# A change to a kernel

A Trainium2 kernel in raw Bass. Each change is traced through the code before it is run; then its result is given, and at the end why.

## The inputs

From the reference program:

~~~python
kernel_name = 'mk_xattn_ffn_d1_seqx_r4_45d182'
~~~

The reference program's inputs, by name, type and shape:

~~~text
x: float32 [32, 128, 256]
ctx_2048: float32 [32, 128, 512]
mask_BxS2_fk1: float32 [32, 128]
L0_xattn_W_src: float32 [512, 512]
L0_xattn_b_src: float32 [512]
L0_xattn_W_tgt: float32 [256, 256]
L0_xattn_b_tgt: float32 [256]
L0_xattn_W_out: float32 [256, 512]
L0_xattn_b_out: float32 [256]
L0_ffn_w1_w: float32 [1024, 256]
L0_ffn_w1_s: float32 [1024]
L0_ffn_w2_w: float32 [1024, 256]
L0_ffn_w2_s: float32 [1024]
L0_ffn_h1_w: float32 [1024, 1024]
L0_ffn_h1_s: float32 [1024]
L0_ffn_h2_w: float32 [1024, 1024]
L0_ffn_h2_s: float32 [1024]
L0_ffn_w3_w: float32 [256, 1024]
L0_ffn_w3_s: float32 [256]
~~~

## The kernel

This version passes the check below. Parts that the changes do not touch are left out, as marked.

~~~python
import numpy as np
import concourse.bass as bass
from concourse import mybir
from contextlib import ExitStack
F32, F32R, I32 = mybir.dt.float32, mybir.dt.float32r, mybir.dt.int32
U16, BF16, F16 = mybir.dt.uint16, mybir.dt.bfloat16, mybir.dt.float16
ALU, ACT, AX = mybir.AluOpType, mybir.ActivationFunctionType, mybir.AxisListType
P = 128
B, D, DC, HID = 32, 256, 512, 1024
HEADS, DH = 8, 32
NB = 2
T = NB * P
TILES = B // NB
KD, KC, KH = D // P, DC // P, HID // P
# ... lines 15 to 20 left out
CH = 1024
CHUNKS = 2 * KD + 2 * KH + KH * D // CH
# ... lines 23 to 26 left out
PER = dict(
# ... lines 28 to 33 left out
    o_done=2, x1_ready=2, stats2=4, veps2=2, rstd2=2, xn2_ready=2, x2t_done=2, x2hi_ready=2, x2_ready=2,
    gate_done=4, up_done=4, sil_ready=8, g_ready=8, mid_done=8, gelu_ready=16,
    x2f_ready=2, hi_ready=12, h_ready=12, out_done=2, scaled=1, y_ready=2, stored=16,
)
def program(nc, x, ctxT, mask_row, mask_col, wsT, wvT, wtT, woT, first_rows, second_rows, x_mask_1, w1T, w2T, h1T, h2T,
            w3T, out):
    st = ExitStack()
    with st:
# ... lines 42 to 47 left out
        W1, W1_raw = with_raw("W1", KD, HID)
        W2, W2_raw = with_raw("W2", KD, HID)
# ... lines 50 to 65 left out
        look_out = sb("look_out", [P, 2, CH], BF16)
        xt2 = nc.alloc_sbuf_tensor_at("xt2", [P, ROWS, KD, NB, DH], F32, offset=at_byte)
        x2T = nc.alloc_sbuf_tensor_at("x2T", [P, ROWS, KD, NB, DH], F32, offset=at_byte + CH * 2)
# ... lines 69 to 139 left out
        def gate_banks(q):
            if q % 2:
                return F[0][:], F[1][:]
            return G[0][:].rearrange("p (h t) -> p h t", h=2), G[1][:].rearrange("p (h t) -> p h t", h=2)
# ... lines 144 to 147 left out
        def is_first(f):
            return isinstance(f, int) and f == 0
        def g_pair(f, q):
            if q >= 8 or is_first(f):
                return g[:, q % 2]
            return (gA, gB)[q // 4][:, 2 * (q % 4):2 * (q % 4) + 2, :]
        def silu_pair(f, q):
            return gB[:, 2 * q:2 * q + 2, :] if is_first(f) else g_pair(f, q)
# ... lines 156 to 216 left out
        x2_ready = sem("x2_ready")
# ... lines 218 to 229 left out
        gate_done = sem("gate_done")
        up_done = sem("up_done")
        sil_ready = sem("sil_ready")
        g_ready = sem("g_ready")
# ... lines 234 to 239 left out
        scaled = [sem(f"scaled{j}") for j in range(2)]
# ... lines 241 to 260 left out
        def at(name, tile, k):
            value = tile * PER[name] + k
            return max(value, 0) if isinstance(value, int) else value
        big = ((w1T, W1_raw, W1), (w2T, W2_raw, W2), (h1T, H1_raw, H1), (h2T, H2_raw, H2), (w3T, W3_raw, W3))
        chunks = [(src[:, k:k + CH // W.shape[2], :], raw[:, k:k + CH // W.shape[2], :], W[:, k:k + CH // W.shape[2], :])
                  for src, raw, W in big for k in range(0, W.shape[1], CH // W.shape[2])]
        assert len(chunks) == CHUNKS
# ... lines 268 to 274 left out
        def wait_ctx(engine, a):
# ... lines 276 to 278 left out
            elif isinstance(a, int) and a == 1:
# ... lines 280 to 282 left out
        def wait_mrow(engine, a):
            if isinstance(a, int) and a == 0:
                engine.wait_ge(firsts_loaded, 16)
            elif isinstance(a, int) and a == 1:
# ... lines 287 to 289 left out
        def high_halves(W):
            return W[:].rearrange("p k m -> p (k m)").bitcast(BF16).rearrange("p (k m two) -> p k m two", k=W.shape[1], two=2)[:, :, :, 1]
        def low_halves(n):
            return chunks[n][1].bitcast(U16).rearrange("p k (m two) -> p (k m) two", two=2)[:, :, 0]
        block = st.enter_context(nc.Block())
        @block.sync
        def _(sp):
# ... lines 297 to 332 left out
            def turn_x2(a):
# ... lines 334 to 337 left out
                sp.wait_ge(x2_ready, at("x2_ready", a - 1, 2))
                sp.wait_ge(up_done, at("up_done", a - 1, 4))
# ... lines 340 to 353 left out
            def tile(f, a, m):
# ... lines 355 to 367 left out
                if is_first(f):
# ... lines 369 to 372 left out
            def load_chunks(ns):
                for n in ns:
                    src, raw, _ = chunks[n]
# ... lines 376 to 401 left out
            with sp.Else():
                sp.wait_ge(chunk_cast, EARLY)
                for src, raw, _ in big[:2]:
# ... lines 405 to 410 left out
            with sp.Else():
                sp.wait_ge(chunk_cast, EARLY + KH)
                sp.wait_ge(up_done, at("up_done", 0, 4))
                sp.wait_ge(raw_loaded, 32)
                for src, raw, _ in big[:3]:
                    sp.dma_start(raw[:], src).then_inc(raw_loaded, 16)
                sp.wait_ge(chunk_cast, CHUNKS)
                for src, raw, _ in big[3:]:
# ... lines 419 to 429 left out
        def _(pe):
            mm = nc.tensor.matmul
            def transposes_x(a):
# ... lines 433 to 435 left out
                elif not isinstance(a, int) or a > 1:
                    pe.wait_ge(sil_ready, at("sil_ready", a - 2, KH - 2))
# ... lines 438 to 442 left out
            def project_k_0(ks):
                for k in ks:
# ... lines 445 to 449 left out
            def project_k(a, c):
# ... lines 451 to 453 left out
                elif not isinstance(a, int) or a > 1:
                    pe.wait_ge(g_ready, at("g_ready", a - 2, KH - 2))
# ... lines 456 to 459 left out
            def project_q(a, cs=range(KD), ks=range(KD)):
                by_dma = not isinstance(a, int) or a > 2
                if by_dma:
                    pe.wait_ge(xT_loaded, at("xT_loaded", a - 3, 64))
                    pe.wait_ge(sil_ready, at("sil_ready", a - 2, KH - 2))
# ... lines 465 to 469 left out
                for c in cs:
                    to = q_part(a, c)
                    for k in ks:
# ... lines 473 to 479 left out
                if cs[-1] == KD - 1 and ks[-1] == KD - 1:
                    ins.then_inc(q_done, 1)
            def project_v(a, js=range(NB)):
# ... lines 483 to 486 left out
                elif not isinstance(a, int) or a > 1:
# ... lines 488 to 494 left out
            def scores(a):
                pe.wait_ge(masked, at("masked", a - 1, 2))
                if isinstance(a, int) and a == 1:
                    pe.wait_ge(x2_ready, at("x2_ready", 0, 2))
                    pe.wait_ge(x2f_ready, at("x2f_ready", 0, 2))
                    pe.wait_ge(qT_ready, at("qT_ready", 1, 2))
                for c in range(KD):
                    pe.wait_ge(kT_ready, at("kT_ready", a, c + 1))
                    pe.wait_ge(qT_ready, at("qT_ready", a, c + 1))
                    for j in range(NB):
                        for r in range(ROWS):
                            rows = slice(r * DH, (r + 1) * DH)
# ... lines 507 to 509 left out
            def transpose_p_0(j, halves):
                for half in halves:
# ... lines 512 to 514 left out
                    else:
                        pe.wait_ge(v_ready, at("v_ready", 0, 2))
                        pe.wait_ge(ptV_ready, 1)
                        if half == 0:
# ... lines 519 to 521 left out
                    for c in range(KD):
                        for r in (2 * half, 2 * half + 1):
                            ins = nc.tensor.transpose(p_banks[j][c][:, r * P:(r + 1) * P], pr[j][:, r, c, :], ident[:])
                        if half == 1:
                            ins.then_inc(pt_done, 1)
            def attend_0(j):
                pe.wait_ge(v_ready, at("v_ready", 0, 2))
                pe.wait_ge(ptA_ready, j + 1)
                pe.wait_ge(ptV_ready, j + 1)
                for c in range(KD):
                    for r in range(ROWS):
                        h = c * ROWS + r
                        ins = mm(tail_banks[j][r * DH:(r + 1) * DH, c * P:(c + 1) * P], v[:, j, h * DH:(h + 1) * DH],
                                 pr[j][:, r, c, :], start=True, stop=True)
                ins.then_inc(av_done, 1)
            def out_proj_x_0(j):
                pe.wait_ge(xnO_ready, at("xnO_ready", 0, 1))
                pe.wait_ge(wo_loaded, 16)
                if j == 0:
                    pe.wait_ge(qT_ready, at("qT_ready", 0, 2))
                else:
                    pe.wait_ge(ptA_ready, 1)
                for k in range(KD):
                    mm(o_banks[j][:, 0:D], xnO[:, k, j * P:(j + 1) * P], WO[:, k, :], start=k == 0, stop=False)
            def out_proj_u_0(j):
                pe.wait_ge(upd_ready, at("upd_ready", 0, j + 1))
                for k in range(KD):
                    ins = mm(o_banks[j][:, 0:D], upd[:, j, k, :], WO[:, KD + k, :], start=False, stop=k == KD - 1)
                ins.then_inc(o_done, 1)
            def transpose_x2_0(j):
                pe.wait_ge(xn2_ready, at("xn2_ready", 0, j + 1))
                for c in range(KD):
                    ins = nc.tensor.transpose(tail_banks[j][:, c * P:(c + 1) * P], xn2[:, j, c * P:(c + 1) * P], ident[:])
                ins.then_inc(x2t_done, 1)
            def attend(a):
                pe.wait_ge(v_ready, at("v_ready", a, 2))
                if isinstance(a, int) and a in (1, TILES - 1):
                    pe.wait_ge(gelu_ready, at("gelu_ready", a - 1, 6))
                else:
                    pe.wait_ge(qT_ready, at("qT_ready", a + 1, 2))
                for j in range(NB):
                    pe.wait_ge(p_loaded[j], at("p_loaded", a - 1, 64))
                    for c in range(KD):
                        for r in range(ROWS):
                            h = c * ROWS + r
                            to = G[0][r * DH:(r + 1) * DH, (j * KD + c) * P:(j * KD + c + 1) * P]
                            ins = mm(to.rearrange("p (t b) -> p t b", t=ROWS), v[:, j, h * DH:(h + 1) * DH],
                                     pT[j][:, :, r * KD + c, :], start=True, stop=True)
                ins.then_inc(av_done, 2)
            def out_proj(a):
                pe.wait_ge(xnO_ready, at("xnO_ready", a, 1))
                pe.wait_ge(wo_loaded, 16)
                if isinstance(a, int) and a == TILES - 1:
                    pe.wait_ge(g_ready, at("g_ready", a - 1, KH))
                else:
                    pe.wait_ge(vb_ready, at("vb_ready", a + 1, 1))
                for j in range(NB):
                    for k in range(2 * KD):
                        if j == 0 and k == KD:
                            pe.wait_ge(upd_ready, at("upd_ready", a, 2))
                        lhsT = xnO[:, k, j * P:(j + 1) * P] if k < KD else upd[:, j, k - KD, :]
                        ins = mm(G[1][:, j * D:(j + 1) * D], lhsT, WO[:, k, :], start=k == 0, stop=k == 2 * KD - 1)
                ins.then_inc(o_done, 2)
            def gate_product(bank, W, k, cols, low, first, last, general):
                if general:
                    return mm(bank, W[1][:, k, cols], (x2l if low else x2h)[:, k, :].bitcast(F32), start=first, stop=last)
                if low:
                    return mm(bank, high_halves(W[0])[:, k, cols], x2q[:, k, :], start=first, stop=last)
                return mm(bank, W[0][:, k, cols], x2h[:, k, :], start=first, stop=last)
            def part_product(bank, W, k, cols, part, first, last, general):
                if general:
                    return mm(bank, W[1][:, k, cols], part[:, k, :].bitcast(F32), start=first, stop=last)
                return mm(bank, W[0][:, k, cols], part[:, k, :], start=first, stop=last)
            def whole_group(bank, W, cols):
                to = bank.rearrange("p (j a i) -> p j a i", j=NB, a=ROWS)
                for k in range(KD):
                    ins = mm(to, W[1][:, k, cols], x2T[:, :, k].rearrange("p a j i -> p j a i"), start=k == 0, stop=k == KD - 1)
                return ins
            def gate_group(f, bank, W, cols, lows, general):
                if general and not is_first(f):
                    return whole_group(bank, W, cols)
                for low in lows:
                    for k in range(KD):
                        ins = gate_product(bank, W, k, cols, low, low == lows[0] and k == 0,
                                           low == lows[1] and k == KD - 1, general)
                return ins
            def gate_up(f, q, general):
                gate_bank, up_bank = gate_banks(q)
                pe.wait_ge(x2_ready, at("x2_ready", f, 2))
                if general and is_first(f):
                    pe.wait_ge(x2f_ready, 2)
                if q == 1 and isinstance(f, int) and f == 0:
                    pe.wait_ge(xnT_ready, at("xnT_ready", 1, 1))
                elif q == 1:
                    pe.wait_ge(scaled[0], at("scaled", f - 1, 1))
                elif q > 1:
                    pe.wait_ge(sil_ready, at("sil_ready", f, 2 * q - 2))
                for h in range(2):
                    cols = slice((2 * q + h) * P, (2 * q + h + 1) * P)
                    ins = gate_group(f, gate_bank[:, h, :], (W1, W1_raw), cols, (h == 1, h == 0), general)
                ins.then_inc(gate_done, 1)
                if q == 0 and isinstance(f, int) and f == 0:
                    pe.wait_ge(kT_ready, at("kT_ready", 1, 2))
                elif q == 1 and isinstance(f, int) and f == 0:
                    pe.wait_ge(vb_ready, at("vb_ready", 1, 1))
                elif q == 1:
                    pe.wait_ge(scaled[1], at("scaled", f - 1, 1))
                elif q > 1:
                    pe.wait_ge(g_ready, at("g_ready", f, 2 * q - 2))
                for h in range(2):
                    cols = slice((2 * q + h) * P, (2 * q + h + 1) * P)
                    ins = gate_group(f, up_bank[:, h, :], (W2, W2_raw), cols, (h == 1, h == 0), general)
                ins.then_inc(up_done, 1)
            def middle_bank(f, q):
                if q == 4:
                    pe.wait_ge(sil_ready, at("sil_ready", f, KH))
                elif q == 5:
                    pe.wait_ge(g_ready, at("g_ready", f, KH))
                    if isinstance(f, int) and f == 0:
                        pe.wait_ge(vb_ready, at("vb_ready", 1, 1))
                elif q == 6 and isinstance(f, int) and f == 0:
                    pe.wait_ge(qT_ready, at("qT_ready", 2, 2))
                elif q == 6 and isinstance(f, int) and f >= TILES - 2:
                    pe.wait_ge(sil_ready, at("sil_ready", f, KH - 2))
                elif q == 7 and isinstance(f, int) and (f == 0 or f >= TILES - 2):
                    pe.wait_ge(gelu_ready, at("gelu_ready", f, 4))
                elif q == 8 and isinstance(f, int) and (f == 0 or f >= TILES - 2):
                    pe.wait_ge(gelu_ready, at("gelu_ready", f, 2))
                elif q == 10 and isinstance(f, int) and f == TILES - 1:
                    pe.wait_ge(gelu_ready, at("gelu_ready", f, 6))
                else:
                    pe.wait_ge(gelu_ready, at("gelu_ready", f, 2 * (q - 5)))
            def middle_steps(f, q, half, ks, general):
                W, hi, lo, low16, whole_g = (((H1, H1_raw), hAh, hAl, hAq, gA) if q < 8 else ((H2, H2_raw), hBh, hBl, hBq, gB))
                m = 2 * (q % 4) + half
                cols = slice(m * P, (m + 1) * P)
                bank = mid_bank(f, q)[:, half, :]
                if is_first(f):
                    for k in ks:
                        if m == 0 and k % 2 == 0:
                            pe.wait_ge(h_ready, at("h_ready", f, q - 4 + k // 2 + 1))
                        part_product(bank, W, k, cols, hi, k == 0, False, general)
                        ins = part_product(bank, W, k, cols, lo, False, k == KH - 1, general)
                elif general:
                    for k in ks:
                        if m == 0 and k % 2 == 0:
                            pe.wait_ge(h_ready, at("h_ready", f, q - 4 + k // 2 + 1))
                        ins = mm(bank, W[1][:, k, cols], whole_g[:, k, :], start=k == 0, stop=k == KH - 1)
                else:
                    lows = (half == 1, half == 0)
                    for low in lows:
                        for k in ks:
                            first, last = low == lows[0] and k == 0, low == lows[1] and k == KH - 1
                            if m == 0 and k % 2 == 0:
                                done, name = (h_ready, "h_ready") if low else (hi_ready, "hi_ready")
                                pe.wait_ge(done, at(name, f, q - 4 + k // 2 + 1))
                            if low:
                                ins = mm(bank, high_halves(W[0])[:, k, cols], low16[:, k, :], start=first, stop=last)
                            else:
                                ins = mm(bank, W[0][:, k, cols], hi[:, k, :], start=first, stop=last)
                if half and ks[-1] == KH - 1:
                    ins.then_inc(mid_done, 1)
            def middle(f, q, half, general):
                if half == 0 and q == 4 and isinstance(f, int) and f == 0:
                    pe.wait_ge(chunk_cast, EARLY + KH)
                if half == 0:
                    middle_bank(f, q)
                middle_steps(f, q, half, range(KH), general)
            def second_layer_steps(ks, general):
                if ks[0] == 0:
                    if general:
                        pe.wait_ge(raw_loaded, 112)
                    middle_bank(0, 8)
                for k in ks:
                    pe.wait_ge(chunk_cast, EARLY + KH + k + 1)
                    middle_steps(0, 8, 0, (k,), general)
            def middle_three(f, q, general):
                three = (q, q + 1, q + 2)
                for ks in (range(4), (4, 5), (6, 7)):
                    for i in three:
                        if ks[0] == 0:
                            middle_bank(f, i)
                        middle_steps(f, i, 0, ks, general)
                for i in three:
                    middle_steps(f, i, 1, range(KH), general)
            def ffn_out(f, general):
                if isinstance(f, int) and f == 0:
                    pe.wait_ge(chunk_cast, CHUNKS)
                order = ((0, range(6)), (1, range(6)), (0, (6, 7)), (1, (6, 7)))
                if isinstance(f, int) and f == TILES - 1:
                    order = ((0, range(6)), (1, range(4)), (0, (6, 7)), (1, range(4, KH)))
                for j, ks in order:
                    if ks[0] == 0:
                        pe.wait_ge(gelu_ready, at("gelu_ready", f, 14 + 2 * j))
                    for k in ks:
                        if j == 0 and k % 2 == 0:
                            pe.wait_ge(h_ready, at("h_ready", f, 8 + k // 2 + 1))
                        for q, h in enumerate((hAh, hAl)):
                            first, last = k == 0 and q == 0, k == KH - 1 and q == 1
                            lhsT = h[:, k, j * P:(j + 1) * P]
                            if general:
                                ins = mm(F[j][:, 0, :], lhsT.bitcast(F32), W3_raw[:, k, :], start=first, stop=last)
                            else:
                                ins = mm(F[j][:, 0, :], lhsT, W3[:, k, :], start=first, stop=last)
                    if ks[-1] == KH - 1:
                        ins.then_inc(out_done, 1)
            def gates_part(f, a, n, general):
                first = isinstance(f, int) and f == 0
                for q in range(4):
                    gate_up(f, q, general)
                    if first and q == 0:
                        scores(1)
                if n is not None:
                    if first:
                        transposes_x(2)
                    project_k(n, 0)
                    project_k(n, 1)
                    project_q(n)
                    project_v(n)
            def middle_part(f, a, n, general):
                first_scores = isinstance(f, int) and f in (0, TILES - 3)
                ends = isinstance(f, int) and f >= TILES - 2
                begun = isinstance(f, int) and f == 0
                for q in range(4, 12):
                    if q == 8 and begun:
                        second_layer_steps(range(KH // 2), general)
                    if q == 8 and first_scores:
                        scores(n)
                    if q == 8 and a is not None:
                        attend(a)
                    if q == 8 and n is not None and not first_scores:
                        scores(n)
                    if q == 8 and a is not None:
                        out_proj(a)
                    if ends and q < 7 or a is None and q in (8, 9, 10):
                        if q % 4 == 0:
                            middle_three(f, q, general)
                    elif q == 8 and begun:
                        second_layer_steps(range(KH // 2, KH), general)
                        middle(f, q, 1, general)
                    else:
                        for half in range(2):
                            middle(f, q, half, general)
                ffn_out(f, general)
            def first_attention():
                project_v(1, [0])
                transpose_p_0(0, (0, 1))
                out_proj_x_0(0)
                transpose_p_0(1, (0,))
                attend_0(0)
                transpose_p_0(1, (1,))
                out_proj_u_0(0)
                out_proj_x_0(1)
                attend_0(1)
                transposes_x(1)
                out_proj_u_0(1)
                project_v(1, [1])
                transpose_x2_0(0)
                project_q(1, [0], [0])
                transpose_x2_0(1)
                project_q(1, [0], [1])
                project_q(1, [1])
            def tiles(general):
                middle_part(0, 1, 2, general)
                with pe.Fori(1, TILES - 3) as i:
                    gates_part(i, i + 1, i + 2, general)
                    middle_part(i, i + 1, i + 2, general)
                gates_part(TILES - 3, TILES - 2, TILES - 1, general)
# ... lines 790 to 795 left out
            for _ in range(WARM):
# ... lines 797 to 825 left out
        def _(act):
            fn = nc.scalar.activation
            def silu(f, q):
                gate_bank, _ = gate_banks(q)
                if q == 0 and isinstance(f, int) and f == 0:
                    act.wait_ge(gscols_ready, 1)
                for p in (2 * q, 2 * q + 1):
                    act.wait_ge(gate_done, at("gate_done", f, q + 1))
                    fn(silu_pair(f, q)[:, p % 2, :], gate_bank[:, p % 2, :], ACT.Silu, scale=gscols[:, p:p + 1]).then_inc(sil_ready, 1)
            def gelu(f, q):
                if is_first(f) or q > 9:
                    act.wait_ge(h_ready, at("h_ready", f, q - 1))
                act.wait_ge(mid_done, at("mid_done", f, q - 3))
                for m in (0, 1):
                    col = KH + 2 * q + m
                    scale = scols[:, col:col + 1] if is_first(f) else lifted_cols[:, col - KH:col - KH + 1]
                    fn(g_pair(f, q)[:, m, :], mid_bank(f, q)[:, m, :], ACT.Gelu, scale=scale).then_inc(gelu_ready, 1)
            def copy_xnT(a):
                act.wait_ge(xt_done, at("xt_done", a, 1))
                act.wait_ge(q_done, at("q_done", a - 1, 1))
                act.wait_ge(xnO_ready, at("xnO_ready", a - 1, 1))
                fn(xnT[:].rearrange("p c t -> p (c t)"), xt_bank(a), ACT.Copy).then_inc(xnT_ready, 1)
            def keep_xnT(a):
                if isinstance(a, int) and a < 3:
                    act.wait_ge(xnT_ready, at("xnT_ready", a, 1))
                else:
                    act.wait_ge(xT_loaded, at("xT_loaded", a - 3, 64))
                act.wait_ge(o_done, at("o_done", a - 1, 2))
                if isinstance(a, int) and a < 3:
                    fn(xnO[:], xnT[:], ACT.Copy).then_inc(xnO_ready, 1)
                else:
                    for k in range(KD):
                        ins = fn(xnO[:, k, :].rearrange("p (j a i) -> p a j i", j=NB, a=ROWS), turned(xnT)[:, :, k], ACT.Copy)
                    ins.then_inc(xnO_ready, 1)
            def exps(a, j):
                act.wait_ge(negmax_ready, at("negmax_ready", a, j + 1))
                for r in range(ROWS):
                    for c in range(KD):
                        h = r * KD + c
                        ins = fn(pr[j][:, r, c, :], pr[j][:, r, c, :], ACT.Exp, bias=nmx[:, j, h:h + 1],
                                 scale=SCALE, accum_out=den[:, j, h:h + 1])
                ins.then_inc(exp_ready, 1)
            def exps_0(j):
                for r in range(ROWS):
                    if r == 0:
                        act.wait_ge(first_negmax, j + 1)
                    elif r == 2:
                        act.wait_ge(negmax_ready, at("negmax_ready", 0, j + 1))
                    for c in range(KD):
                        h = r * KD + c
                        ins = fn(pr[j][:, r, c, :], pr[j][:, r, c, :], ACT.Exp, bias=nmx[:, j, h:h + 1],
                                 scale=SCALE, accum_out=den[:, j, h:h + 1])
                    if r == 1:
                        ins.then_inc(first_exp, 1)
                ins.then_inc(exp_ready, 1)
            def scale_v(a):
                act.wait_ge(vb_ready, at("vb_ready", a, 1))
                act.wait_ge(mcol_loaded, at("mcol_loaded", a - 1, 16))
                act.wait_ge(av_done, at("av_done", a - 1, 2))
                for j in range(NB):
                    fn(v[:, j, :], vb[:, j, :], ACT.Copy, scale=mcol[:, j:j + 1]).then_inc(v_ready, 1)
            def copy_pT_0(j):
                act.wait_ge(pt_done, 2 * j + 1)
                fn(pr[j][:, :, 0, :], p_banks[j][0].rearrange("p (r t) -> p r t", r=ROWS), ACT.Copy).then_inc(ptA_ready, 1)
            def copy_upd_0(j):
                act.wait_ge(av_done, at("av_done", 0, j + 1))
                fn(upd[:, j].rearrange("p c t -> p (c t)"), tail_banks[j][:, 0:KD * P], ACT.Copy).then_inc(upd_ready, 1)
            def x2_hi_0(j):
                act.wait_ge(x2t_done, at("x2t_done", 0, j + 1))
                fn(x2h[:, :, j * P:(j + 1) * P], tail_banks[j][:, 0:KD * P].rearrange("p (c t) -> p c t", c=KD),
                   ACT.Copy).then_inc(x2hi_ready, 1)
            def copy_upd(a):
                act.wait_ge(av_done, at("av_done", a, 2))
                act.wait_ge(o_done, at("o_done", a - 1, 2))
                fn(upd[:].rearrange("p j c t -> p (j c t)"), G[0][:], ACT.Copy).then_inc(upd_ready, 2)
            def x2_hi(a):
                act.wait_ge(x2T_loaded, at("x2T_loaded", a - 1, 64))
                act.wait_ge(up_done, at("up_done", a - 1, 4))
                for k in range(KD):
                    fn(x2h[:, k, :].rearrange("p (j a i) -> p a j i", j=NB, a=ROWS), x2T[:, :, k], ACT.Copy).then_inc(x2hi_ready, 1)
            def look(ns):
                for n in ns:
                    act.wait_ge(chunk_loaded[n], 16)
                    looked = on_act.index(n)
                    act.wait_ge(act_looked, max(looked - 1, 0))
                    fn(look_out[:, looked % 2, :], low_halves(n), ACT.Copy,
                       accum_out=low_bits[:, n:n + 1]).then_inc(act_looked, 1)
            def sum_squares(ns):
                for n in ns:
                    _, _, W = chunks[n]
                    act.wait_ge(squares_ready, n)
                    fn(y[:].rearrange("p j n -> p (j n)").bitcast(BF16)[:, 0:CH], W.rearrange("p k m -> p (k m)").bitcast(F32), ACT.Square,
                       accum_out=squares[:, n:n + 1]).then_inc(squares_ready, 1)
            def tile(f, a, n):
                first = isinstance(f, int) and f == 0
                early = isinstance(f, int) and f == TILES - 2
                for q in range(4):
                    silu(f, q)
                    if first:
                        look((on_act[10:12], on_act[12:13], on_act[13:14], on_act[14:15])[q])
                if first:
                    copy_xnT(2)
                    look(on_act[15:])
                if a is not None:
                    if not early:
                        exps(a, 0)
                    if first:
                        scale_v(1)
                    exps(a, 1)
                if not first:
                    act.wait_ge(lifted_cols_ready, 3)
                for q in range(4, 12):
                    gelu(f, q)
                    if first and q == 5:
                        act.wait_ge(raw_loaded, 80)
                    if first and q in (5, 6, 7):
                        sum_squares(((0, 1), (2, 3), (4, 5))[q - 5])
                    if a is not None and q == 7:
                        copy_upd(a)
                        if n is not None:
                            scale_v(n)
                        if isinstance(f, int) and f == TILES - 3:
                            exps(n, 0)
                    if first and q == 7:
                        sum_squares(range(6, 10))
                    if n is not None and q == 8:
                        keep_xnT(n)
                    if first and q == 8:
                        sum_squares((10, 11))
                    if a is not None and q == 10:
                        x2_hi(a)
            for k in range(KC):
                act.dma_start(WK[:, k, :], wsT[:, k, :]).then_inc(k_step_loaded[k], 16)
            act.wait_ge(consts_ready, 2)
            fn(act_set[:], neg_half[:, 0:1], ACT.Exp).then_inc(act_set_ready, 1)
            copy_xnT(0)
            keep_xnT(0)
            look(on_act[:3])
            exps_0(0)
            exps_0(1)
            look(on_act[3:4])
            copy_pT_0(0)
            look(on_act[4:5])
            copy_upd_0(0)
            copy_pT_0(1)
            look(on_act[5:6])
            copy_upd_0(1)
            copy_xnT(1)
            look(on_act[6:7])
            keep_xnT(1)
            look(on_act[7:8])
            act.wait_ge(firsts_loaded, 16)
            fn(gscols[:], scols[:, 0:2 * KH], ACT.Copy, scale=1.0 / LIFT).then_inc(gscols_ready, 1)
            x2_hi_0(0)
            x2_hi_0(1)
            look(on_act[8:10])
            tile(0, 1, 2)
            with act.Fori(1, TILES - 3) as i:
                tile(i, i + 1, i + 2)
            tile(TILES - 3, TILES - 2, TILES - 1)
            tile(TILES - 2, TILES - 1, None)
            tile(TILES - 1, None, None)
        @block.vector
        def _(dve):
            V = nc.vector
            def keep_residual(f):
                dve.wait_ge(x1_ready, at("x1_ready", f, 2))
                dve.wait_ge(y_ready, at("y_ready", f - 1, 2))
                V.tensor_copy(res[:], x1[:]).then_inc(res_ready, 1)
            def ln1_stats(a):
                wait_x(dve, a)
                for j in range(NB):
                    V.bn_stats(st1[:, j, :], x_of(a)[:, j, :]).then_inc(stats1, 1)
                dve.wait_ge(stats1, at("stats1", a, 2))
                dve.sem_inc(stats_seen, 1)
# ... lines 1001 to 1066 left out
            def mask_max_0(j, half):
                rows, heads = slice(2 * half, 2 * half + 2), slice(half * HEADS // 2, (half + 1) * HEADS // 2)
# ... lines 1069 to 1073 left out
                if half:
# ... lines 1075 to 1080 left out
                if half:
# ... lines 1082 to 1087 left out
                if half:
# ... lines 1089 to 1091 left out
            def normalise_0(half):
                heads = slice(half * HEADS // 2, (half + 1) * HEADS // 2)
                if half:
# ... lines 1095 to 1101 left out
                p4 = pr[1][:, 2 * half:2 * half + 2].rearrange("p r c s -> p (r c) s")
                ins = V.tensor_tensor(p4, p4, rden[:, 1, heads].unsqueeze(2).broadcast_to([P, HEADS // 2, P]), ALU.mult)
                ins.then_inc(probs_ready if half else first_probs, 1)
# ... lines 1105 to 1128 left out
            def x2_lo_0(j):
                dve.wait_ge(x2hi_ready, at("x2hi_ready", 0, j + 1))
                part = slice(j * P, (j + 1) * P)
                V.tensor_tensor(x2q[:, :, part], tail_banks[j][:, 0:KD * P].rearrange("p (c t) -> p c t", c=KD),
                                x2h[:, :, part].bitcast(F32), ALU.subtract).then_inc(x2_ready, 1)
            def x2_full_0():
                for j in range(NB):
                    part = slice(j * P, (j + 1) * P)
# ... lines 1137 to 1160 left out
            def x2_lo(a):
                dve.wait_ge(x2hi_ready, at("x2hi_ready", a, 2))
                dve.wait_ge(up_done, at("up_done", a - 1, 4))
                for k in range(KD):
                    V.tensor_tensor(x2q[:, k, :].rearrange("p (j a i) -> p a j i", j=NB, a=ROWS), x2T[:, :, k],
                                    x2h[:, k, :].rearrange("p (j a i) -> p a j i", j=NB, a=ROWS).bitcast(F32),
                                    ALU.subtract).then_inc(x2_ready, 1)
# ... lines 1168 to 1181 left out
            def gate_times_up(f, q):
                _, up_bank = gate_banks(q)
                dve.wait_ge(up_done, at("up_done", f, q + 1))
                if is_first(f) and q > 1:
# ... lines 1186 to 1188 left out
                scales = gscols[:, KH:2 * KH] if is_first(f) else lifted_cols[:, 0:KH]
                for p in (2 * q, 2 * q + 1):
                    gate, sil = g_pair(f, q)[:, p % 2, :], silu_pair(f, q)[:, p % 2, :]
                    dve.wait_ge(sil_ready, at("sil_ready", f, p + 1))
                    V.scalar_tensor_tensor(gate, up_bank[:, p % 2, :], scales[:, p:p + 1],
                                               sil, ALU.mult, ALU.mult).then_inc(g_ready, 1)
            def split(f, q):
                hi, lo = ((hAh, hAl), (hBh, hBl), (hAh, hAl))[q // 4]
                if q < 8 and not is_first(f):
                    lo = (hAq, hBq)[q // 4]
                pair = slice(2 * (q % 4), 2 * (q % 4) + 2)
                whole_g = g_pair(f, q)
                if q < 4:
                    dve.wait_ge(g_ready, at("g_ready", f, 2 * q + 2))
                    dve.wait_ge(out_done, at("out_done", f - 1, 2))
                elif q < 8:
                    dve.wait_ge(gelu_ready, at("gelu_ready", f, 2 * (q - 4) + 2))
                    dve.wait_ge(mid_done, at("mid_done", f - 1, 8))
                    if q == 4 and is_first(f):
# ... lines 1208 to 1211 left out
                if 4 <= q < 8 and not is_first(f):
# ... lines 1213 to 1236 left out
            def scale_out(f, j):
# ... lines 1238 to 1241 left out
                V.tensor_tensor(y[:, j, :], F[j][:, 0, :], s3_bc, ALU.mult).then_inc(scaled[j], 1)
            def add_residual(f, j):
                dve.wait_ge(scaled[j], at("scaled", f, 1))
# ... lines 1245 to 1252 left out
            def tile(f, a, n, m):
# ... lines 1254 to 1280 left out
                elif n is not None:
# ... lines 1282 to 1318 left out
                elif n is not None:
# ... lines 1320 to 1380 left out
        def _(pool):
# ... lines 1382 to 1407 left out
            def cast(n):
                _, raw, W = chunks[n]
# ... lines 1410 to 1412 left out
                Gp.tensor_copy(W, raw).then_inc(chunk_cast, 1)
# ... lines 1414 to 1521 left out
~~~

## The check

Each version is built for the chip and then run in the instruction-level simulator with its race detector on. The run must end, and the outputs must be finite and agree with the reference within bounds. A version can fail by a data race, a semaphore race, a deadlock, NaN or inf, wrong values, a read of memory that it has not written, or a refusal by the build. The simulator fills memory that was never written with NaN and refuses most reads of bytes that still belong to an earlier tile. The race detector takes semaphore waits and drains, with what follows from them, as order. Queue order serves between TensorE's matmuls and transposes, except in the row-tile case below; on another engine it does not order a compute instruction's write after an earlier compute instruction's read, whatever the distance. It also counts as data races, when nothing orders them, two engines on one PSUM bank and 32-partition quadrant, reads included; two matmuls from different row tiles of one tiling mode into one bank and quadrant; and two Pool instructions in which different Q7 cores both read or both write the same 16 partitions, the cores being counted from each operand's start partition. A wait on an engine's compute instruction covers its earlier compute instructions. Most reads of SBUF or PSUM bytes last written under another tensor's name are refused, padding included.

## Change 1, to the kernel above

~~~diff
--- before.py
+++ after.py
@@ -912,9 +912,9 @@
                        accum_out=low_bits[:, n:n + 1]).then_inc(act_looked, 1)
             def sum_squares(ns):
                 for n in ns:
-                    _, _, W = chunks[n]
+                    _, W, _ = chunks[n]
                     act.wait_ge(squares_ready, n)
-                    fn(y[:].rearrange("p j n -> p (j n)").bitcast(BF16)[:, 0:CH], W.rearrange("p k m -> p (k m)").bitcast(F32), ACT.Square,
+                    fn(y[:].rearrange("p j n -> p (j n)").bitcast(BF16)[:, 0:CH], W.rearrange("p k m -> p (k m)"), ACT.Square,
                        accum_out=squares[:, n:n + 1]).then_inc(squares_ready, 1)
             def tile(f, a, n):
                 first = isinstance(f, int) and f == 0
~~~

### Trace

1. The diff has one hunk, in `sum_squares(ns)` on the scalar engine. `_, _, W = chunks[n]` becomes `_, W, _ = chunks[n]`, so the input is the raw slice instead of the cast slice. The `.bitcast(F32)` on the input is dropped. The output (`y` viewed as BF16), `squares`, the semaphores and the calls are unchanged.

2. Shapes. `chunks` holds `(src, raw, W)` slices of `CH // W.shape[2]` rows. For W1, W2 and H1 the last dimension is HID = 1024, so each slice is [128, 1, 1024]. The rearrange gives [128, 1024] fp32, matching the output's `0:CH`. W1 gives chunks 0-1, W2 gives 2-3, H1 gives 4-11, H2 gives 12-19 and W3 gives 20-21. Is the operand legal? `raw[:].bitcast(U16)` is used for looks and `raw` goes into `bitcast(F32)`-free fp32 matmuls in `mm(bank, W[1][:, k, cols], ...)`, so raw is fp32 in SBUF. ScalarE can read it, and the operand is legal.

3. Calls. With q = 5, 6, 7 the chunks are (0,1), (2,3), (4,5). The second q = 7 call covers 6 to 9 and q = 8 covers (10, 11). All twelve follow `act.wait_ge(raw_loaded, 80)`. In the printed `Else` branches the loads are two tensors (32), three tensors (80) and two more (112). So 80 covers the reload of W1, W2 and H1 on the general path. The lines that bring `raw_loaded` to 80 on the other path are left out, but the wait is unconditional in the passing code.

4. Does the new read meet a writer without order? The `Else` waits for `chunk_cast` EARLY + KH before the reload of `big[:3]`, and the scalar engine waits for 80 after it. On the general path the raw writes are therefore finished. Later raw loads address `big[3:]`, outside chunks 0-11. On the fast path the physical bytes read depend on where raw sits. If they are W's bytes, the order is exactly that of the old read, so no new race arises.

5. Where does raw sit? Separate storage for both copies of 22 chunks would take 2 x 22 x 4096 = 180224 bytes per partition. Moreover, the general branch reloads `raw[:]` from `src` only after the casts. That reload would be pointless if `Gp.tensor_copy(W, raw)` left raw intact. So raw and W occupy the same bytes and the cast is in place.

6. Under which name were those bytes last written? On the fast path the DMA writes raw, then `Gp.tensor_copy(W, raw).then_inc(chunk_cast, 1)` writes W. PE reads them as `W[0]`, under W. No printed fast-path write returns them to raw. On the general path `sp.dma_start(raw[:], src)` writes them last under raw, and PE reads `W[1]`. The matmuls thus pick the name by the path.

7. Which path does the check run? The old `sum_squares` read W after the 80. Had the reload occurred with separate names, that read would have met bytes last written as raw and been refused. The version passes, so with separate names the run takes the fast path. There the new read of raw, starting with chunk 0 at q = 5 of tile 0, meets bytes last written by the cast under W. Ordering does not help with that.

8. Could raw be only a bitcast view of the same tensor? The definition of `with_raw` is left out. Elsewhere plain views are spelled out in place, as in `lhsT.bitcast(F32)` and `x2h[:, k, :].bitcast(F32)`, and overlapping storage is made with `alloc_sbuf_tensor_at`, as for `xt2` and `x2T`. A returned second handle, next to an old read that took W and bitcast it, suggests two named tensors. With a view, the new operand would be the same fp32 bytes and nothing would change.

9. Values. The bytes are the same under either name, so `squares` would hold the same sums. Wrong values do not follow from the swap, and the `squares_ready` chain with one increment per chunk is untouched, so no hang follows.

10. Weighing. The only candidate fault is the read of chunk 0 through raw after the in-place cast wrote it as W. It would be met on every schedule of the fast path. The remaining doubt is whether `with_raw` allocates two names or gives a view. The forecast is a refusal of the read in `sum_squares`, on bytes that belong to the cast tensor.

Verdict before the run: it reads memory that it has not written, or goes out of bounds (chance of passing: 30 in 100).

### Result

The version read memory that it had not written, or went out of bounds.

~~~text
RuntimeError: Attempt to read data for sbuf tensor W1_raw_49 (id: 7) accessed memory that's potentially conflicting with
  - W1 (line 43, 
~~~

## Why change 1 failed

Another version passed the same check. Against the failing version (the hunks that bear on the fault; 4 others are left out):

~~~diff
--- before.py
+++ after.py
@@ -912,9 +942,9 @@
                        accum_out=low_bits[:, n:n + 1]).then_inc(act_looked, 1)
             def sum_squares(ns):
                 for n in ns:
-                    _, W, _ = chunks[n]
+                    _, _, W = chunks[n]
                     act.wait_ge(squares_ready, n)
-                    fn(y[:].rearrange("p j n -> p (j n)").bitcast(BF16)[:, 0:CH], W.rearrange("p k m -> p (k m)"), ACT.Square,
+                    fn(y[:].rearrange("p j n -> p (j n)").bitcast(BF16)[:, 0:CH], W.rearrange("p k m -> p (k m)").bitcast(F32), ACT.Square,
                        accum_out=squares[:, n:n + 1]).then_inc(squares_ready, 1)
             def tile(f, a, n):
                 first = isinstance(f, int) and f == 0
~~~

`Gp.tensor_copy(W, raw).then_inc(chunk_cast, 1)` writes each big weight chunk under the cast tensor's name. The change makes `sum_squares` take `_, W, _ = chunks[n]`, so its `fn(..., ACT.Square, ...)` reads through the raw tensor instead. The message shows that reading `W1_raw_49` touches memory conflicting with `W1`: the two names share storage, and the bytes last belonged to `W1`. Likely the first refused read is chunk 0, in `sum_squares(((0, 1), (2, 3), (4, 5))[q - 5])` at q = 5 of tile 0; the message names only the tensors.

The rule comes from the check: "Most reads of SBUF or PSUM bytes last written under another tensor's name are refused". The repair restores `_, _, W = chunks[n]` and `.bitcast(F32)`, so the Square reads under the name that the cast wrote. It puts the name right without changing the data, because the bitcast to fp32 reads the same 4-byte words.

Only the checker objects. The same bytes are read at the same place, behind the same waits `act.wait_ge(raw_loaded, 80)` and `act.wait_ge(squares_ready, n)`, so a chip would form the same sums; not run. If the general branch reloads `raw[:]` first, the W name would be the mismatched one there; not run.

The trace in hindsight. The forecast was right, and by the right cause. Step 6 decided it: the cast writes under W and no printed fast-path write returns the bytes to raw.

Step 2 misquotes one line: it says "`raw[:].bitcast(U16)` is used for looks", while the code has `chunks[n][1].bitcast(U16)`. The operand is still the raw slice, so nothing changes. The recounts hold: 22 chunks, 2 x 22 x 4096 = 180224 bytes, and loads of 32, 80 and 112.

Steps 5 and 8 inferred shared storage and two tensor names because `with_raw` is left out; step 7 inferred the fast path. The message settles both the sharing and the two names, and with them the doubt in step 8 about a mere view. It fits the fast path without naming it.

To carry over. When an edit swaps an operand between two tensor names over one storage, find which name last wrote those bytes on the path that runs: the check refuses most reads under the other name even where the bytes and the order are unchanged.
